# A change to a kernel

A Trainium2 kernel in Tile for eight cores. Each change is traced through the code before it is run; then its result is given, and at the end why.

## The inputs

From the reference program:

~~~python
kernel_name = 'mk_prb_d1_jaxref_r2_e63069'
_drawn_inputs = setup_float32
def setup_float32(seed: int=0):
    np.random.seed(seed)
    _w = jnp.asarray
    def _L0_attn_setup():
        import jax, jax.numpy as jnp
        import numpy as np
        B, N, DM, H = (1, 1024, 512, 16)
        CURV = 1.0
        key = jax.random.key(0)
        ks = jax.random.split(key, 5)
        s = 1.0 / np.sqrt(DM)
        x = jax.random.normal(ks[0], (B, N, DM), dtype=jnp.float32)
        Wq = jax.random.uniform(ks[1], (DM, DM), jnp.float32, -s, s)
        Wk = jax.random.uniform(ks[2], (DM, DM), jnp.float32, -s, s)
        Wv = jax.random.uniform(ks[3], (DM, DM), jnp.float32, -s, s)
        Wo = jax.random.uniform(ks[4], (DM, DM), jnp.float32, -s, s)
        return {'x': x, 'Wq': Wq, 'Wk': Wk, 'Wv': Wv, 'Wo': Wo}
    _L0_attn_in = _L0_attn_setup()
    def _L0_ffn_setup():
        import jax, jax.numpy as jnp
        import numpy as np
        INT4_QMAX = 7.0
        def simulate_quantize_int4(w):
            scale = jnp.max(jnp.abs(w)) / INT4_QMAX
            q = jnp.clip(jnp.round(w / scale), -8.0, 7.0)
            return q * scale
        key = jax.random.key(0)
        k_x, k_w, k_bias, k_a, k_b = jax.random.split(key, 5)
        d_in, features, rank = (512, 512, 16)
        x = jax.random.normal(k_x, (4, 4096, d_in), dtype=jnp.float32)
        kernel = jax.random.normal(k_w, (d_in, features), dtype=jnp.float32)
        bias = jax.random.normal(k_bias, (features,), dtype=jnp.float32)
        a = jax.random.normal(k_a, (d_in, rank), dtype=jnp.float32) * (1.0 / np.sqrt(d_in))
        b = jax.random.normal(k_b, (rank, features), dtype=jnp.float32) * 0.01
        return {'x': x, 'kernel': kernel, 'bias': bias, 'a': a, 'b': b}
    _L0_ffn_in = _L0_ffn_setup()
    _d = {'L0_attn_x': _L0_attn_in['x'], 'L0_attn_Wq': _L0_attn_in['Wq'], 'L0_attn_Wk': _L0_attn_in['Wk'], 'L0_attn_Wv': _L0_attn_in['Wv'], 'L0_attn_Wo': _L0_attn_in['Wo'], 'L0_ffn_kernel': _L0_ffn_in['kernel'], 'L0_ffn_bias': _L0_ffn_in['bias'], 'L0_ffn_a': _L0_ffn_in['a'], 'L0_ffn_b': _L0_ffn_in['b']}
    _x0 = _d['L0_attn_x']
    _d['L0_attn_x'] = jax.random.normal(jax.random.fold_in(jax.random.key(0), 1), (8, 1024, 512), dtype=_x0.dtype)
    del _x0
    return _d
def setup_float32(seed=0):
    import zlib
    import numpy as np
    out = dict(_drawn_inputs(seed))
    spreads = {}
    factors = {'L0_attn_Wq': 8.0,
     'L0_attn_Wk': 8.0,
     'L0_attn_Wv': 8.0,
     'L0_attn_Wo': 8.0,
     'L0_ffn_a': 8.0,
     'L0_ffn_b': 8.0}
    for name, (base, spread) in spreads.items():
        noise = np.random.default_rng([zlib.crc32(name.encode()), seed]).standard_normal(out[name].shape)
        drawn = base * np.exp(spread * noise) if base else spread * noise
        out[name] = jnp.asarray(drawn.astype(out[name].dtype))
    for name, factor in factors.items():
        out[name] = (out[name] * factor).astype(out[name].dtype)
    return out
def setup_inputs():
    return {k: jnp.asarray(v).astype(jnp.bfloat16) for k, v in setup_float32(0).items()}
~~~

## The kernel

This version passes the check below.

~~~python
from contextlib import ExitStack
import concourse.bass as bass
import concourse.tile as tile
from concourse import mybir
from concourse.libnrt import PhysicalAddress, get_dma_mask_from_physical, logical_to_physical_core_id
from concourse.masks import make_identity
A = mybir.ActivationFunctionType
ALU = mybir.AluOpType
AX = mybir.AxisListType
F32 = mybir.dt.float32
BF = mybir.dt.bfloat16
ET = mybir.EngineType
NT = 8
H = 16
HD = 32
EPS = 1e-5
CHUNKS = [(0, 512), (512, 256), (768, 128), (896, 128)]
def input_shard_spec():
    return {"L0_attn_x": (("core_a", "core_b", "hbm"), None, None)}
def chip_peer_phys(arm, rank):
    base = arm.logical - arm.logical % 8
    return logical_to_physical_core_id(base + rank, arm.node_id_4)
def kernel(tc, ins, outs):
    nc = tc.nc
    x_in = ins["L0_attn_x"]
    out = outs[0]
    pe, dve, act, pool = nc.tensor, nc.vector, nc.scalar, nc.gpsimd
    with tc.sbuf_pool(name="const", bufs=1) as cp, \
         tc.sbuf_pool(name="work", bufs=2) as wp, \
         tc.sbuf_pool(name="att", bufs=4) as ap_, \
         tc.psum_pool(name="ps", bufs=3) as sp, \
         tc.psum_pool(name="po", bufs=1) as pp:
        act.preload_act_table(A.Sqrt)
        def stile(dtype, name):
            n = 1024 if dtype == F32 else 2048
            return sp.tile([128, n], dtype, name=name, tag="S")
        def mtile(dtype, name):
            return pp.tile([128, 512 if dtype == F32 else 1024], dtype, name=name, tag="M")
        idt = cp.tile([128, 128], BF, name="idt")
        make_identity(nc, idt[:])
        epst = cp.tile([128, 1], F32, name="epst")
        dve.memset(epst[:], EPS)
        m1 = cp.tile([128, 1], F32, name="m1")
        dve.memset(m1[:], -1.0)
        p1 = cp.tile([128, 1], F32, name="p1")
        dve.memset(p1[:], 1.0)
        x_sb = cp.tile([128, NT, 512], BF, name="x_sb")
        xv = x_in[0].rearrange("(t p) d -> p t d", p=128)
        w0 = cp.tile([128, 3, 512], BF, name="w0")
        w_sb = {}
        def load_x(t):
            nc.sync.dma_start(out=x_sb[:, t:t + 2, :], in_=xv[:, t:t + 2, :])
        load_x(0)
        for i, nm in enumerate(("q", "k", "v")):
            nc.sync.dma_start(out=w0[:, i, :], in_=ins[f"L0_attn_W{nm}"][0:128, :])
        for t in range(2, NT, 2):
            load_x(t)
        for nm, tg in (("q", "r"), ("k", "z"), ("v", "z2")):
            w_sb[nm] = ap_.tile([128, 3, 512], BF, name=f"w{nm}", tag=tg)
            nc.sync.dma_start(out=w_sb[nm][:],
                              in_=ins[f"L0_attn_W{nm}"][128:512, :].rearrange("(t p) d -> p t d", p=128))
        w_sb["o"] = ap_.tile([128, 4, 512], BF, name="wo", tag="r")
        nc.sync.dma_start(out=w_sb["o"][:], in_=ins["L0_attn_Wo"].rearrange("(t p) d -> p t d", p=128))
        kw = ap_.tile([128, 4, 512], BF, name="kw", tag="z")
        nc.sync.dma_start(out=kw[:], in_=ins["L0_ffn_kernel"].rearrange("(t p) d -> p t d", p=128))
        la = cp.tile([128, 4, 16], BF, name="la")
        nc.sync.dma_start(out=la[:], in_=ins["L0_ffn_a"].rearrange("(t p) r -> p t r", p=128))
        lb = cp.tile([16, 512], BF, name="lb")
        nc.sync.dma_start(out=lb[:], in_=ins["L0_ffn_b"][:, :])
        biasr = cp.tile([128, 512], BF, name="biasr")
        dve.memset(biasr[:], 0.0)
        nc.sync.dma_start(out=biasr[0:1, :], in_=ins["L0_ffn_bias"].rearrange("(o f) -> o f", o=1))
        feat2 = [cp.tile([128, NT, 2, 4, 64], BF, name=f"feat{i}") for i in range(2)]
        vneg = cp.tile([128, NT, H, 33], BF, name="vneg")
        mblk = cp.tile([128, 8, 2, 66], BF, name="mblk")
        ecol = cp.tile([128, 128], BF, name="ecol")
        ones = cp.tile([128, 128], BF, name="ones")
        ones0 = cp.tile([128, 128], BF, name="ones0")
        def fill_feat(f):
            pool.memset(f[:, :, :, :, 32:64], 0.0)
            pool.memset(f[:, :, 0, :, 32:35], 1.0)
            pool.memset(f[:, :, 1, :, 35:37], 1.0)
        def fill_rest():
            fill_feat(feat2[1])
            pool.memset(ones[:], 1.0)
            pool.memset(ones0[:], 0.0)
            pool.memset(ones0[0:1, :], 1.0)
        fill_feat(feat2[0])
        WT = cp.tile([128, 4, 4, 384], BF, name="WT")
        WoT = cp.tile([128, 4, 512], BF, name="WoT")
        def wtrans0():
            pt = stile(BF, "ptw")
            for i in range(3):
                for kt in range(4):
                    pe.transpose(pt[:, (kt * 3 + i) * 128:(kt * 3 + i + 1) * 128],
                                 w0[:, i, kt * 128:(kt + 1) * 128], idt[:])
            act.copy(WT[:, :, 0, :], pt[:, 0:1536].rearrange("p (k c) -> p k c", k=4))
        def wtrans(hq):
            for k2 in (0, 2):
                pt = mtile(BF, "ptw")
                for i, nm in enumerate(("q", "k", "v")):
                    for k in range(2):
                        pe.transpose(pt[:, (k * 3 + i) * 128:(k * 3 + i + 1) * 128],
                                     w_sb[nm][:, hq - 1, (k2 + k) * 128:(k2 + k + 1) * 128], idt[:])
                yield
                dve.tensor_copy(WT[:, k2:k2 + 2, hq, :], pt[:, 0:768].rearrange("p (k c) -> p k c", k=2))
        xnT = cp.tile([128, 4, 1024], BF, name="xnT")
        for t2 in range(0, NT, 2):
            mv = wp.tile([128, 2, 2], F32, name="mv")
            xn = wp.tile([128, 2, 512], BF, name="xn")
            for t in range(t2, t2 + 2):
                st = wp.tile([128, 6], F32, name="st")
                dve.bn_stats(st[:], x_sb[:, t, :])
                dve.bn_aggr(mv[:, t - t2, :], st[:])
            sd = wp.tile([128, 2], F32, name="sd")
            act.activation(sd[:], mv[:, :, 1], A.Sqrt, bias=epst[:])
            rs = wp.tile([128, 2], F32, name="rs")
            dve.reciprocal(rs[:], sd[:])
            nm_ = wp.tile([128, 2], F32, name="nm_")
            dve.scalar_tensor_tensor(nm_[:], mv[:, :, 0], -1.0, rs[:], ALU.mult, ALU.mult)
            for t in range(2):
                pool.tensor_scalar(xn[:, t, :], x_sb[:, t2 + t, :], rs[:, t:t + 1], nm_[:, t:t + 1],
                                   ALU.mult, ALU.add)
            if t2 == 0:
                wtrans0()
            pt = stile(BF, "pt")
            for kt in range(4):
                for t in range(2):
                    pe.transpose(pt[:, (kt * 2 + t) * 128:(kt * 2 + t + 1) * 128],
                                 xn[:, t, kt * 128:(kt + 1) * 128], idt[:])
            act.copy(xnT[:, :, t2 * 128:(t2 + 2) * 128],
                     pt[:, 0:1024].rearrange("p (k t) -> p k t", k=4))
        pool.memset(vneg[:, :, :, 32:33], -1.0)
        pool.memset(mblk[:], 0.0)
        pool.memset(ecol[:], 0.0)
        pool.memset(ecol[:].rearrange("p (a b) -> p a b", a=2)[:, :, 32:33], 1.0)
        QK = [cp.tile([128, 2, 1024], BF, name=f"QK{i}") for i in range(8)]
        qk_sb = [cp.tile([128, NT, 8, 32], BF, name=f"qk{i}") for i in range(2)]
        n2all = cp.tile([128, 4, NT, 8], F32, name="n2all")
        def feature_mm(hq, t2):
            ps = stile(F32, "pqkv")
            for t in range(2):
                for kt in range(4):
                    pe.matmul(ps[:, t * 512:t * 512 + 384], xnT[:, kt, (t2 + t) * 128:(t2 + t + 1) * 128],
                              WT[:, kt, hq, :], start=(kt == 0), stop=(kt == 3))
            pv = ps[:].rearrange("p (t c) -> p t c", t=2)
            sl = slice(t2, t2 + 2)
            act.copy(qk_sb[hq % 2][:, sl].rearrange("p t h d -> p t (h d)"), pv[:, :, 0:256])
            act.activation(vneg[:, sl, hq * 4:hq * 4 + 4, 0:32],
                           pv[:, :, 256:384].rearrange("p t (h d) -> p t h d", d=32), A.Copy, scale=-1.0)
        def feature_mm1(hq, t):
            ps = mtile(F32, "pqkv")
            for kt in range(4):
                pe.matmul(ps[:, 0:384], xnT[:, kt, t * 128:(t + 1) * 128],
                          WT[:, kt, hq, :], start=(kt == 0), stop=(kt == 3))
            yield
            act.copy(qk_sb[hq % 2][:, t].rearrange("p h d -> p (h d)"), ps[:, 0:256])
            act.activation(vneg[:, t, hq * 4:hq * 4 + 4, 0:32],
                           ps[:, 256:384].rearrange("p (h d) -> p h d", d=32), A.Copy, scale=-1.0)
        def feature_vec(hq, t0, n):
            f = feat2[hq % 2]
            sl = slice(t0, t0 + n)
            qk = qk_sb[hq % 2][:, sl]
            sq = wp.tile([128, 4, 8, 32], BF, name="sq")
            dve.tensor_tensor(sq[:, 0:n], qk, qk, ALU.mult)
            n2 = n2all[:, hq, sl, :]
            dve.tensor_reduce(n2, sq[:, 0:n], AX.X, ALU.add)
            am = wp.tile([128, 4, 8], F32, name="am")
            dve.tensor_scalar(am[:, 0:n, 0:4], n2[:, :, 0:4], 0.5, -0.5, ALU.mult, ALU.add)
            dve.tensor_scalar(am[:, 0:n, 4:8], n2[:, :, 4:8], -0.5, 0.5, ALU.mult, ALU.add)
            al = wp.tile([128, 4, 8], F32, name="al")
            dve.reciprocal(al[:, 0:n], am[:, 0:n])
            hl = wp.tile([128, 4, 8, 2], BF, name="hl")
            dve.tensor_copy(hl[:, 0:n, :, 0], al[:, 0:n])
            dve.tensor_tensor(hl[:, 0:n, :, 1], al[:, 0:n], hl[:, 0:n, :, 0], ALU.subtract)
            for a in range(2):
                (dve if a and hq == 0 else pool).tensor_tensor(
                    f[:, sl, a, :, 0:32], qk[:, :, 4 * a:4 * a + 4, :],
                    al[:, 0:n, 4 * a:4 * a + 4].unsqueeze(3).to_broadcast([128, n, 4, 32]), ALU.mult)
            pool.tensor_copy(f[:, sl, 0, :, 35:37], hl[:, 0:n, 0:4, :])
            pool.tensor_copy(f[:, sl, 0, :, 37:39], hl[:, 0:n, 0:4, :])
            pool.tensor_scalar(f[:, sl, 1, :, 33:35], hl[:, 0:n, 4:8, :], -1.0, 0.0, ALU.mult, ALU.add)
            pool.tensor_scalar(f[:, sl, 1, :, 37:39], hl[:, 0:n, 4:8, 0:1].to_broadcast([128, n, 4, 2]),
                               -1.0, 0.0, ALU.mult, ALU.add)
        def feature_pair(hq, hp):
            f = feat2[hq % 2]
            g = hq * 2 + hp
            q = QK[g]
            for a in (1, 0):
                pt = mtile(BF, "ptf")
                for t in range(NT):
                    pe.transpose(pt[:, t * 128:(t + 1) * 128], f[:, t, a, 2 * hp:2 * hp + 2, :], idt[:])
                yield
                (act.copy if g == 0 and a == 0 else dve.tensor_copy)(q[:, a, :], pt[:])
            pm = mtile(F32, "pm")
            for t in range(NT):
                for i, lt in enumerate((f[:, t, 1, 2 * hp:2 * hp + 2, :], ecol[:])):
                    pe.matmul(pm[:, 0:66], lt, vneg[:, t, 2 * g:2 * g + 2, :],
                              start=(t + i == 0), stop=(t == NT - 1 and i == 1))
            yield
            for s in range(2):
                r0, c0 = 64 * s, 33 * s
                act.activation(mblk[r0:r0 + 64, g, 0, c0:c0 + 33], pm[r0:r0 + 64, c0:c0 + 33], A.Copy, scale=-1.0)
                dve.scalar_tensor_tensor(mblk[r0:r0 + 64, g, 1, c0:c0 + 33], pm[r0:r0 + 64, c0:c0 + 33], -1.0,
                                         mblk[r0:r0 + 64, g, 0, c0:c0 + 33], ALU.mult, ALU.subtract)
            ready.add(g)
        ready = set()
        Weff = cp.tile([128, 4, 512], BF, name="Weff")
        aT = cp.tile([16, 512], BF, name="aT")
        qf = ap_.tile([128, 2048], BF, name="qf", tag="z2")
        def sc(nm):
            return cp.tile([128, 1], F32, name=nm)
        s0, e0, e1, s_, e2, e3, fl, Fm, rc, r7, mx, gm = (sc(f"sc{i}") for i in range(12))
        def ffn_prep0():
            for k2 in (0, 2):
                pt = mtile(BF, "ptwo")
                for k in range(2):
                    for ot in range(4):
                        pe.transpose(pt[:, (k * 4 + ot) * 128:(k * 4 + ot + 1) * 128],
                                     w_sb["o"][:, ot, (k2 + k) * 128:(k2 + k + 1) * 128], idt[:])
                yield
                dve.tensor_copy(WoT[:, k2:k2 + 2, :], pt[:].rearrange("p (k o) -> p k o", k=2))
            yield
            dve.tensor_reduce(mx[:], kw[:].rearrange("p a b -> p (a b)"), AX.X, ALU.max, apply_absolute_value=True)
            dg = wp.tile([128, 128], BF, name="dg")
            dve.tensor_scalar(dg[:], idt[:], mx[:], None, ALU.mult)
            yield
            pm = mtile(F32, "pmx")
            pe.matmul(pm[:, 0:128], ones[:], dg[:], start=True, stop=True)
            yield
            dve.tensor_reduce(gm[:], pm[:, 0:128], AX.X, ALU.max)
            dve.tensor_scalar(s0[:], gm[:], 1.0 / 7.0, None, ALU.mult)
            dve.tensor_scalar(e0[:], s0[:], 8.0, gm[:], ALU.mult, ALU.subtract)
            dve.tensor_tensor(e1[:], e0[:], s0[:], ALU.subtract)
            dve.scalar_tensor_tensor(s_[:], e1[:], -1.0 / 7.0, s0[:], ALU.mult, ALU.add)
            dve.tensor_scalar(e2[:], s_[:], 8.0, gm[:], ALU.mult, ALU.subtract)
            dve.tensor_tensor(e3[:], e2[:], s_[:], ALU.subtract)
            dve.tensor_scalar(fl[:], e3[:], 3.5 * 2.0 ** 23, gm[:], ALU.mult, ALU.is_gt)
            dve.tensor_scalar(Fm[:], fl[:], -(2.0 ** -18), 1.0, ALU.mult, ALU.add)
            dve.reciprocal(rc[:], gm[:])
            dve.tensor_scalar(r7[:], rc[:], 7.0, None, ALU.mult)
        def ffn_prep1():
            kwf = kw[:].rearrange("p a b -> p (a b)")
            t1 = ap_.tile([128, 2048], F32, name="t1", tag="c2", bufs=2)
            pool.tensor_scalar(t1[:], kwf, r7[:], 384.0, ALU.mult, ALU.add)
            pool.tensor_scalar(t1[:], t1[:], -384.0, Fm[:], ALU.add, ALU.mult)
            yield
            MG = 1.5 * 2.0 ** 23
            dve.tensor_scalar(qf[:], t1[:], MG, MG, ALU.add, ALU.subtract)
            dve.tensor_scalar(qf[:], qf[:], 7.0, -8.0, ALU.min, ALU.max)
            yield
            pa = mtile(BF, "pa")
            for kt in range(4):
                pe.transpose(pa[0:16, kt * 128:(kt + 1) * 128], la[:, kt, :], idt[:])
            yield
            dve.tensor_copy(aT[:], pa[0:16, 0:512])
        def ffn_prep2(kt):
            pl = mtile(F32, "pl")
            pe.matmul(pl[:, 0:512], aT[:, kt * 128:(kt + 1) * 128], lb[:], start=True, stop=True)
            yield
            dve.scalar_tensor_tensor(Weff[:, kt, :], qf[:, kt * 512:(kt + 1) * 512], s_[:], pl[:, 0:512], ALU.mult, ALU.add)
        class Unit:
            pass
        units = []
        for ci, (c0, cw) in enumerate(CHUNKS):
            js = 512 // cw
            for g in range(8):
                for jp in range(4 // js):
                    u = Unit()
                    u.ci, u.g, u.jp, u.c0, u.cw, u.js, u.itc = ci, g, jp, c0, cw, js, cw // 128
                    u.first, u.last = jp == 0, jp == 4 // js - 1
                    u.n = len(units)
                    u.A = u.n % 3 == 0
                    u.P = u.n % 6 == 1 if ci == 0 else u.n % 3 == 1
                    units.append(u)
        Obs = {}
        def S(u, jj):
            q = QK[u.g]
            if jj == 0:
                if u.A:
                    u.c2 = ap_.tile([128, 2, 1024], F32, name="c2", bufs=2)
                else:
                    u.z = ap_.tile([128, 2, 1024], BF, name="z")
                    u.z2 = ap_.tile([128, 2, 1024], BF, name="z2")
            ps = stile(F32, "sc")
            for j in range(u.js):
                jt = (u.jp * 2 + jj) * u.js + j
                for s in range(2):
                    o = s * 512 + j * u.cw
                    pe.matmul(ps[:, o:o + u.cw], q[64 * s:64 * s + 64, 1, jt * 128:(jt + 1) * 128],
                              q[64 * s:64 * s + 64, 0, u.c0:u.c0 + u.cw], start=True, stop=True,
                              skip_group_check=True)
            if u.A:
                act.activation(u.c2[:, jj, :], ps[:], A.Square, bias=p1[:])
            else:
                dve.tensor_scalar(u.z[:, jj, :], ps[:], 0.0, None, ALU.max)
                pool.tensor_scalar(u.z2[:, jj, :], u.z[:, jj, :], 2.0, 1.0, ALU.add, ALU.mult)
        def mulz(u):
            if not u.A:
                (pool if u.P else dve).tensor_tensor(u.z[:], u.z[:], u.z2[:], ALU.mult)
        def sqrt(u):
            u.r = ap_.tile([128, 2, 2, u.js, u.cw], BF, name="r", tag="r")
            rf = u.r[:].rearrange("p a s j c -> p (a s j c)")
            if u.A:
                act.activation(rf, u.c2[:].rearrange("p a c -> p (a c)"), A.Sqrt, bias=m1[:])
                dve.tensor_scalar(rf, rf, 0.0, None, ALU.max)
            else:
                act.activation(rf, u.z[:].rearrange("p a c -> p (a c)"), A.Sqrt)
        def PV(u):
            g, itc = u.g, u.itc
            if u.first:
                if u.g == 0:
                    Obs[u.ci] = wp.tile([128, 4, 512], BF, name="Ob")
                PV.po = pp.tile([128, 4, 66], F32, name="po", tag="O")
                for i in range(itc * 2):
                    it, hl = i // 2, i % 2
                    pe.matmul(PV.po[:, it, :], QK[g][:, 0, u.c0 + it * 128:u.c0 + (it + 1) * 128],
                              mblk[:, g, hl, :], start=(i == 0), stop=False, skip_group_check=True)
            po = PV.po
            for jj in range(2):
                for j in range(u.js):
                    jt = (u.jp * 2 + jj) * u.js + j
                    for s in range(2):
                        for it in range(itc):
                            pe.matmul(po[:, it, 33 * s:33 * s + 33], u.r[:, jj, s, j, it * 128:(it + 1) * 128],
                                      vneg[:, jt, 2 * g + s, :], start=False,
                                      stop=(jt == 7 and s == 1 and it == itc - 1), skip_group_check=True)
            if u.last:
                Ob = Obs[u.ci]
                rec = wp.tile([128, 4, 2], F32, name="rec")
                pov = po[:, 0:itc, :].rearrange("p i (s e) -> p i s e", s=2)
                dve.reciprocal(rec[:, 0:itc, :], pov[:, :, :, 32])
                dve.tensor_tensor(Ob[:, 0:itc, g * 64:g * 64 + 64].rearrange("p i (s d) -> p i s d", s=2),
                                  pov[:, :, :, 0:32],
                                  rec[:, 0:itc, :].unsqueeze(3).to_broadcast([128, itc, 2, 32]), ALU.mult)
                if g == 7:
                    side.append(out_stage(u.ci, Ob))
        def send(si, t0, n, ob):
            rows = slice(t0 * 128, (t0 + n) * 128)
            for arm in tc.SwitchCoreId([ET.Pool, ET.SP], n=256):
                rank = arm.logical % 8
                root = PhysicalAddress.from_phys(chip_peer_phys(arm, 0), node_id=arm.node_id_4)
                if rank:
                    mask = get_dma_mask_from_physical(arm.pa.phys, root.phys)
                    cc.remote_dma(lands[si][rank - 1].rearrange("(t p) d -> p t d", p=128), ob[:, 0:n, :],
                                  remote_sem=cc.sems[si], pid=root.pnc,
                                  routing_id=root.rid, dma_engine_mask=mask)
                else:
                    nc.sync.dma_start(out=out[0, rows, :].rearrange("(t p) d -> p t d", p=128),
                                      in_=ob[:, 0:n, :])
                    todo = ([sends[si - 1]] if si else []) + ([(si, rows)] if si == NS - 1 else [])
                    for sj, rj in todo:
                        inc = sum(bin(get_dma_mask_from_physical(chip_peer_phys(arm, r), root.phys)).count("1")
                                  for r in range(1, 8))
                        cc.wait_inc(cc.sems[sj], inc, acquire=[lands[sj][:]])
                        for b in range(1, 8):
                            nc.sync.dma_start(out=out[b, rj, :], in_=lands[sj][b - 1])
            sends.append((si, rows))
        def out_stage(ci, Ob):
            c0, cw = CHUNKS[ci]
            itc = cw // 128
            OT = wp.tile([128, 4, 4, 128], BF, name="OT", bufs=1)
            for it in range(itc):
                t = c0 // 128 + it
                pt = mtile(BF, "pto")
                for kt in range(4):
                    pe.transpose(pt[:, kt * 128:(kt + 1) * 128], Ob[:, it, kt * 128:(kt + 1) * 128], idt[:])
                yield
                dve.tensor_copy(OT[:, it], pt[:, 0:512].rearrange("p (k t) -> p k t", k=4))
                if it % 2 == 0:
                    ob = wp.tile([128, 2, 512], BF, name="ob")
                pf = mtile(F32, "pf")
                for kt in range(4):
                    pe.matmul(pf[:], xnT[:, kt, t * 128:(t + 1) * 128], Weff[:, kt, :], start=(kt == 0), stop=False)
                pe.matmul(pf[:], ones0[:], biasr[:], start=False, stop=False)
                pe.matmul(pf[:], idt[:], x_sb[:, t, :], start=False, stop=False)
                for kt in range(4):
                    pe.matmul(pf[:], OT[:, it, kt, :], WoT[:, kt, :], start=False, stop=(kt == 3))
                yield
                act.copy(ob[:, it % 2, :], pf[:])
                if it % 2 or it == itc - 1:
                    yield
                    send(len(sends), t - it % 2, it % 2 + 1, ob)
        NS = sum((cw // 128 + 1) // 2 for _, cw in CHUNKS)
        sends = []
        lands = []
        for c0, cw in CHUNKS:
            for i2 in range(0, cw // 128, 2):
                n = min(2, cw // 128 - i2)
                lands.append(nc.dram_tensor(f"land{len(lands)}", [7, n * 128, 512], BF))
        stack = ExitStack()
        cc = stack.enter_context(tc.collective(replica_groups=[list(range(8))],
                                               shared_outs=[l[:] for l in lands], sems=NS))
        cc.wait_entry_barrier(synchronizes=[l[:] for l in lands])
        for t2 in range(0, NT, 2):
            feature_mm(0, t2)
            feature_vec(0, t2, 2)
        for _ in feature_pair(0, 0):
            pass
        fill_rest()
        def once(fn, *args):
            fn(*args)
            yield
        side = [feature_pair(0, 1)]
        for hq in range(1, 4):
            side.append(wtrans(hq))
            for t4 in (0, 4):
                side += [feature_mm1(hq, t) for t in range(t4, t4 + 4)]
                side.append(once(feature_vec, hq, t4, 4))
            side += [feature_pair(hq, hp) for hp in range(2)]
        side += [ffn_prep0(), ffn_prep1()] + [ffn_prep2(kt) for kt in range(4)]
        def step(n=1):
            for _ in range(n):
                while side:
                    if next(side[0], side) is side:
                        side.pop(0)
                    else:
                        break
        N = len(units)
        for n in range(N + 3):
            u = units[n] if n < N else None
            p = units[n - 1] if 1 <= n <= N else None
            p2 = units[n - 2] if 2 <= n <= N + 1 else None
            while u and u.g not in ready:
                step()
            if u:
                S(u, 0)
            step()
            if p:
                mulz(p)
            if p2 and p2.P and not p2.A:
                sqrt(p2)
            if u:
                S(u, 1)
            if p and (p.A or not p.P):
                sqrt(p)
            step()
            if n >= 3:
                PV(units[n - 3])
            if n < 12:
                step()
        while side:
            step()
        stack.close()
~~~

## The check

Each version is built for the chip and then run in the instruction-level simulator with its race detector on. The run must end, and the outputs must be finite and agree with the reference within bounds. A version can fail by a data race, a semaphore race, a deadlock, NaN or inf, wrong values, a read of memory that it has not written, or a refusal by the build. The simulator fills memory that was never written with NaN and refuses most reads of bytes that still belong to an earlier tile. Tile gives a tile its slot at its first write; tiles of one tag take their slots in the order in which the code first writes them, while other ready work may be reordered; a deadlock over slots is found when the kernel is built.

## Change 1, to the kernel above

~~~diff
--- before.py
+++ after.py
@@ -56,12 +56,12 @@
         for t in range(2, NT, 2):
             load_x(t)
         for nm, tg in (("q", "r"), ("k", "z"), ("v", "z2")):
-            w_sb[nm] = ap_.tile([128, 3, 512], BF, name=f"w{nm}", tag=tg)
+            w_sb[nm] = cp.tile([128, 3, 512], BF, name=f"w{nm}")
             nc.sync.dma_start(out=w_sb[nm][:],
                               in_=ins[f"L0_attn_W{nm}"][128:512, :].rearrange("(t p) d -> p t d", p=128))
-        w_sb["o"] = ap_.tile([128, 4, 512], BF, name="wo", tag="r")
+        w_sb["o"] = wp.tile([128, 4, 512], BF, name="wo", tag="OT", bufs=1)
         nc.sync.dma_start(out=w_sb["o"][:], in_=ins["L0_attn_Wo"].rearrange("(t p) d -> p t d", p=128))
-        kw = ap_.tile([128, 4, 512], BF, name="kw", tag="z")
+        kw = wp.tile([128, 4, 512], BF, name="kw", tag="Ob")
         nc.sync.dma_start(out=kw[:], in_=ins["L0_ffn_kernel"].rearrange("(t p) d -> p t d", p=128))
         la = cp.tile([128, 4, 16], BF, name="la")
         nc.sync.dma_start(out=la[:], in_=ins["L0_ffn_a"].rearrange("(t p) r -> p t r", p=128))
@@ -107,7 +107,7 @@
         xnT = cp.tile([128, 4, 1024], BF, name="xnT")
         for t2 in range(0, NT, 2):
             mv = wp.tile([128, 2, 2], F32, name="mv")
-            xn = wp.tile([128, 2, 512], BF, name="xn")
+            xn = wp.tile([128, 2, 512], BF, name="xn", tag="xs")
             for t in range(t2, t2 + 2):
                 st = wp.tile([128, 6], F32, name="st")
                 dve.bn_stats(st[:], x_sb[:, t, :])
@@ -161,7 +161,7 @@
             f = feat2[hq % 2]
             sl = slice(t0, t0 + n)
             qk = qk_sb[hq % 2][:, sl]
-            sq = wp.tile([128, 4, 8, 32], BF, name="sq")
+            sq = wp.tile([128, 4, 8, 32], BF, name="sq", tag="xs")
             dve.tensor_tensor(sq[:, 0:n], qk, qk, ALU.mult)
             n2 = n2all[:, hq, sl, :]
             dve.tensor_reduce(n2, sq[:, 0:n], AX.X, ALU.add)
@@ -207,7 +207,7 @@
         ready = set()
         Weff = cp.tile([128, 4, 512], BF, name="Weff")
         aT = cp.tile([16, 512], BF, name="aT")
-        qf = ap_.tile([128, 2048], BF, name="qf", tag="z2")
+        qf = kw[:].rearrange("p a b -> p (a b)")
         def sc(nm):
             return cp.tile([128, 1], F32, name=nm)
         s0, e0, e1, s_, e2, e3, fl, Fm, rc, r7, mx, gm = (sc(f"sc{i}") for i in range(12))
@@ -310,7 +310,7 @@
             g, itc = u.g, u.itc
             if u.first:
                 if u.g == 0:
-                    Obs[u.ci] = wp.tile([128, 4, 512], BF, name="Ob")
+                    Obs[u.ci] = wp.tile([128, 4, 512], BF, name="Ob", tag="Ob")
                 PV.po = pp.tile([128, 4, 66], F32, name="po", tag="O")
                 for i in range(itc * 2):
                     it, hl = i // 2, i % 2
@@ -359,7 +359,7 @@
         def out_stage(ci, Ob):
             c0, cw = CHUNKS[ci]
             itc = cw // 128
-            OT = wp.tile([128, 4, 4, 128], BF, name="OT", bufs=1)
+            OT = wp.tile([128, 4, 4, 128], BF, name="OT", tag="OT", bufs=1)
             for it in range(itc):
                 t = c0 // 128 + it
                 pt = mtile(BF, "pto")
@@ -416,6 +416,7 @@
                         side.pop(0)
                     else:
                         break
+        man = stack.enter_context(tc.manual_schedule(engines={ET.PE, ET.Activation, ET.DVE, ET.Pool}))
         N = len(units)
         for n in range(N + 3):
             u = units[n] if n < N else None
~~~

### Trace

1. The hunks in order.
 - Hunk 1: `w_sb["q"|"k"|"v"]` leave tags r, z, z2 of `ap_` for three private `cp` tiles of 3072 bytes per partition. `wo` moves to `wp` tag "OT" (bufs=1), and `kw` to `wp` tag "Ob" (2 slots).
 - Hunk 2: `xn` takes tag "xs".
 - Hunk 3: `sq` takes tag "xs" too.
 - Hunk 4: `qf` is no longer a tile. It is a flat view of `kw`.
 - Hunk 5: `Obs` names tag "Ob" explicitly.
 - Hunk 6: `OT` names tag "OT" explicitly.
 - Hunk 7: `tc.manual_schedule` over PE, Activation, DVE and Pool is entered before the main loop. Its body is not printed; the name is read as keeping these four engines in code order. SP is not listed.

2. Space, in bytes per partition, small tiles padded to 32.
 - `cp`: idt 256, x_sb 8192, w0 3072, la 128, lb 1024, biasr 1024, feat 16384, vneg 8448, mblk 2112, ecol/ones/ones0 768, WT 12288, WoT 4096, xnT 8192, QK 32768, qk 8192, n2all 1024, Weff 4096, aT 1024, fifteen scalars 480, new weights 9216. Sum 122784.
 - `wp`: six small tags 192, xs 2048, am/al/hl 384, dg 256, Ob 4096, ob 2048 give 9024. Twice that is 18048, and OT adds 4096, so 22144.
 - `ap_`: c2 16384, and r, z, z2 at four times 4096 each, 49152. Sum 65536.
 - Total 210464. The Trainium skill's SBUF page gives about 208 KiB usable after the descriptor scratch, 212992. So about 2,400 bytes remain on the printed tiles. It fits narrowly.

3. Are the moved weights written before being read? Each `w_sb[nm]` is filled by `dma_start` from rows 128:512, and `wtrans` reads index `hq - 1`, 0 to 2, of 3. `wo` has all four row blocks loaded, and `ffn_prep0` reads `ot` 0..3. Same names, same shapes, so these reads see written bytes.

4. Tag xs: `xn` and `sq` are both 2048 bytes, two slots. Could an `xn` still be wanted when `sq` needs its slot? All four `xn` tiles are consumed by their `pe.transpose` calls before the first `feature_vec` in the code, and each `sq` is read by the `tensor_reduce` that follows at once. With n=2, `sq[:, 0:n]` is written and the same slice is read. Closed.

5. `qf` over `kw`. The readers of `kw` are `dve.tensor_reduce(mx[:], kw...)` and `pool.tensor_scalar(t1[:], kwf, ...)`. The overwrite is `dve.tensor_scalar(qf[:], t1[:], MG, MG, ...)`, which takes `t1` after Pool's second pass, hence after `kwf` has been read in full. Nothing reads the raw weights later; `ffn_prep2` wants the quantised ones. The dtype is BF in both cases and the view is 2048 wide, so values are unchanged. `qf[:]` indexes an access pattern, legal as `rf` and others are sliced.

6. With engines held in code order, a slot whose old tile is last read after the new tile's first write would lock up if that read is queued behind the waiting write. The first question: does Ob1 want the `kw` slot before `ffn_prep2(3)` is done?
 - Yields in `side`: `feature_pair` 3; `wtrans` 2; each `feature_mm1` 1; each `once` 1. The start is 3, each hq is 2+10+6=18, so 57. `ffn_prep0` adds 5, `ffn_prep1` 3, `ffn_prep2` 4: 69. A step consumes one yield and runs the finished tail along with the next head, so the last tail falls in step 70.
 - Steps: three per n for n<12, i.e. 36, then two per n. Steps 69 and 70 fall in n=28.
 - CHUNKS give 32, 16, 8 and 8 units. Ob0 is first written at PV(u3), n=6, in the free slot. Ob1 is first written at PV(u33), the last unit of g=0, in n=36.
 - 28 is before 36. `kw` is finished eight iterations earlier.

7. The `while u and u.g not in ready` loop: g=1 is ready at step 4, wanted at n=4 after 12 steps. g=2 at step 19, wanted after 24. g=4 at 37, wanted at n=16 after 44. g=7 at 58, wanted at n=28 after 68. No forced steps, so the count holds; forced ones would only bring the side work forward.

8. The later Ob tiles. Ob2 (n=51) follows Ob0: `out_stage(0)` is queued in n=34, and its last transposes of `Ob` are in its eighth step, n=38. Ob3 (n=59) follows Ob1: `out_stage(1)` is queued in n=50, transposing for it=1 in its third step, n=52. Both releases precede in code order.

9. `OT` reuses `wo`'s only slot. `wo` is last read in `ffn_prep0`'s second transpose group, about step 59, n=23; `out_stage(0)` first writes OT at n=35. The out stages run one after another at the head of `side`, so each OT is read by its `pf` matmuls before the next is written.

10. The other tags in code order.
 - r, four slots: during iteration n the live ones are units n-3, n-2, n-1, since `PV(units[n - 3])` ends each iteration. Three.
 - z: units n, n-1, n-2, three of four. z2 is freed at `mulz`, two of four.
 - c2, two slots: `t1` is written in step 63, the first step of n=25, beside unit 24's c2, whose Sqrt is in the same iteration before step 64 reads `t1`. Unit 27 writes its c2 at n=27, after both are read. Unit 21's was freed at n=22.
 - S, three slots, is read right after its matmuls. M is used only by the generator at the head, which reads it before the next `mtile`; O is read at `u.last` before the next `u.first`. PSUM stays 12+2+2 KiB.

11. Could an in-order queue cross another one? Every operand in the loop is produced by an earlier line: P units get `mulz` at n+1 and `sqrt(p2)` at n+2, before PV at n+3. So code order is itself a valid order, and four queues following it form no cycle. SP stays free, but its loads precede the loop and its stores depend only on `ob`.

12. Pool in `send`: on the root `cc.wait_inc` for `sends[si-1]` may hold a queue until peers deliver. Peers wait for nothing from the root after the entry barrier, so the wait is met. `ob` slots are freed by these transfers. How `SwitchCoreId` behaves within a manual section is in unseen lines.

13. Weighing: no read without a writer and no slot cycle came out of the counts. The riskiest new access is Ob1's write into `kw`'s slot, closed by the side queue ending in n=28 before PV(u33) at n=36. The remaining exposure is about 2,400 bytes of space and the unprinted manual section. The forecast is that the version should pass.

Verdict before the run: it passes the check (chance of passing: 80 in 100).

### Result

The version passed the check.

## Why change 1 passed

A near version deadlocked:

~~~text
concourse.bass_interp.DeadlockException: Deadlock detected!
Tile r_683 (needed by I-684, InstActivation from kernel.py::305) is waiting for a slot of tag 'r' (without tag= or offset=, a tile's tag is its name) of pool 'att' (bufs=4); all of that tag's slots are held by r_618, r_624, wo_136, wq_130.
Tile pqkv_688 (needed by I-689, InstMatmult from kernel.py::154) is waiting for a slot of tag 'M' of pool 'po' (bufs=1); all of that tag's slots are held by pqkv_673.
If the tiles on a line above must be live at the same time, raise bufs= for their tag or give some of them another tag.
[cut]
~~~

From that version to this one (the hunks that bear on the fault; 5 others are left out):

~~~diff
--- before.py
+++ after.py
@@ -57,10 +57,10 @@
             load_x(t)
         for nm, tg in (("q", "r"), ("k", "z"), ("v", "z2")):
-            w_sb[nm] = ap_.tile([128, 3, 512], BF, name=f"w{nm}", tag=tg)
+            w_sb[nm] = cp.tile([128, 3, 512], BF, name=f"w{nm}")
             nc.sync.dma_start(out=w_sb[nm][:],
                               in_=ins[f"L0_attn_W{nm}"][128:512, :].rearrange("(t p) d -> p t d", p=128))
-        w_sb["o"] = ap_.tile([128, 4, 512], BF, name="wo", tag="r")
+        w_sb["o"] = wp.tile([128, 4, 512], BF, name="wo", tag="OT", bufs=1)
         nc.sync.dma_start(out=w_sb["o"][:], in_=ins["L0_attn_Wo"].rearrange("(t p) d -> p t d", p=128))
-        kw = ap_.tile([128, 4, 512], BF, name="kw", tag="z")
+        kw = wp.tile([128, 4, 512], BF, name="kw", tag="Ob")
         nc.sync.dma_start(out=kw[:], in_=ins["L0_ffn_kernel"].rearrange("(t p) d -> p t d", p=128))
         la = cp.tile([128, 4, 16], BF, name="la")
~~~

`man = ... tc.manual_schedule(engines={ET.PE, ET.Activation, ET.DVE, ET.Pool})` is read as keeping those four queues in code order (its body is not printed, but the cycle in the message fits that reading), so every first write needs a free slot, or one whose freeing line is not queued behind it. Tag 'r' was the weak place.

By the code, at n=4 units 1 and 2 hold two r tiles, likely `r_618` and `r_624`. In the near version `wq` and `wo` hold the other two, because `wtrans(2)`, `wtrans(3)` and `ffn_prep0` come later. `sqrt` of unit 3, likely `r_683`, then waits on Activation. Behind it sit the `act.copy` and the `act.activation` into `vneg` that would release `pqkv_673`, so `pqkv_688`, the next `feature_mm1` matmul, waits on PE for the one M slot. `PV` of unit 1, which would release `r_618`, is behind that matmul: a cycle. The message supplies the slot rule; the code supplies the order.

Here `cp.tile([128, 3, 512], BF, name=f"w{nm}")` and `tag="OT"` take both weights out of 'r', so three live units meet four slots. `kw` in "Ob" is finished by n=28, before `Ob1` at n=36, and `wo` by n=23, before `OT` at n=35.

The tags of `w_sb` and `wo` also stand in the passing kernel. There no manual section held code order, so a ready copy could go ahead of the blocked Sqrt.

On a chip. No chip run of this version is shown, and a pass in the simulator leaves that open.

The trace in hindsight. The forecast was right, for real reasons. Step 10's count of r (three live of four) decided it, and steps 6, 8 and 9 closed the moved tiles; their numbers recount correctly.

Step 11 is false in "its stores depend only on `ob`": the root's SP also stores `lands[sj][b - 1]`, which depends on the announced counts. Step 12 is false in "may hold a queue until peers deliver": by default `cc.wait_inc` executes nothing and holds no engine; the root's later reads and writes of `lands[sj]` wait for the count. Step 10 overcounts z: every third unit is an A unit and takes no z, so at most two of the four slots are live, which errs on the safe side. Step 5 is false in that `rf` is sliced: the code passes `rf` whole, and `pv` and `pov` are among the views that it slices.

The result settles that the tiles of step 2 fit, and that the section builds and ends with `SwitchCoreId` inside. Steps 1, 6 and 8 to 12 rested on a guess about `manual_schedule`, whose body is not printed.

To carry over. When a change fixes several engines to code order, count for each tag the tiles live at each first write in that order, with long-lived borrowers such as weights included, and check that the line freeing a slot is not queued behind the one waiting for it.
